# A change to a kernel

A Trainium2 kernel in raw Bass. Each change is traced through the code before it is run; then its result is given, and at the end why.

## The inputs

From the reference program:

~~~python
kernel_name = 'mk_vit_tower_d1_tok_img768_r4_71fe2c'
~~~

The reference program's inputs, by name, type and shape:

~~~text
x: float32 [16, 3, 128, 128]
L0_tok_patch_w: float32 [192, 3, 16, 16]
L0_tok_patch_b: float32 [192]
L0_tok_ln_g: float32 [192]
L0_tok_ln_b: float32 [192]
L0_tok_qkv_w: float32 [192, 576]
L0_tok_qkv_b: float32 [576]
L0_tok_proj_w: float32 [192, 192]
L0_tok_proj_b: float32 [192]
L0_tok_ff1_w: float32 [192, 768]
L0_tok_ff1_b: float32 [768]
L0_tok_ff2_w: float32 [768, 192]
L0_tok_ff2_b: float32 [192]
L0_attn_w_in: float32 [576, 192]
L0_attn_w_out: float32 [192, 192]
L0_ffn_w_fc: float32 [768, 192]
L0_ffn_b_fc: float32 [768]
L0_ffn_w_proj: float32 [192, 768]
L0_ffn_b_proj: float32 [192]
L0_ffn_alpha_e: float32 [3]
L0_ffn_alpha_r: float32 [3]
~~~

## The kernel

This version passes the check below. Parts that the changes do not touch are left out, as marked.

~~~python
from contextlib import ExitStack
import concourse.bass as bass
from concourse import mybir
ALU = mybir.AluOpType
ACT = mybir.ActivationFunctionType
AX = mybir.AxisListType
F32 = mybir.dt.float32
F16 = mybir.dt.float16
BF16 = mybir.dt.bfloat16
ABSMAX = bass.bass_isa.ReduceOp.absmax
B, C, IMG, PATCH = 16, 3, 128, 16
D, F, HEADS = 192, 768, 12
GRID = IMG // PATCH
WIN = GRID * GRID
T = B * WIN
DH = D // HEADS
TILES = T // 128
DUOS = TILES // 2
HALVES = 2
HALF = T // HALVES
HT = HALF // 128
CH = D // 2
CHUNKS = 2
KP = C * PATCH * PATCH // 128
FM = F // 128
PAIRS = HEADS // 2
PPC = PAIRS // CHUNKS
LN_EPS = 1e-5
QMAX = 127.0
TINY = 1e-8
BANKS = 8
MAGIC = 1.5 * 2.0 ** 23
MIXES = 9
# ... lines 34 to 38 left out
I16 = mybir.dt.int16
ROWS = ["patch_b", "ln_g", "ln_b", "v_b", "proj_b", "ff2_b", "ffn_b_proj"]
def task_list():
# ... lines 42 to 48 left out
    def qkv(h):
# ... lines 50 to 53 left out
    t += stack("xT", 0) + ff1("ff1", 0) + stack("xT", 1) + ff1("ff1", 1) + ff2(0) + qkv(0)[:4]
    t += [("mixA", i) for i in range(4)] + [("mixB", i) for i in range(3)] + [("mixC",)] + qkv(0)[4:]
    def score(h, g):
        return [("sc", h, g), ("sc", h, g + 1)]
    t += score(0, 0) + ff2(1)[:1] + score(0, 2) + ff2(1)[1:] + score(0, 4) + qkv(1)
    def contexts(h):
        return [("ov", u) for u in (2 * h, 2 * h + 1)]
    def projected(h):
        return [("oT", h, c) for c in range(CHUNKS)] + [("proj", u) for u in (2 * h, 2 * h + 1)]
    t += per_pair("pt", 0) + score(1, 0) + contexts(0) + score(1, 2) + score(1, 4) + projected(0)
    t += per_pair("pt", 1) + contexts(1) + projected(1)
    t += stack("x2T", 0) + ff1("ff1b", 0) + stack("x2T", 1) + ff1("ff1b", 1)
    t += [("ff2b", u) for u in range(DUOS)]
    def raw_qkv(h):
        return ([("aT", h, c) for c in range(CHUNKS)] + [("aq", h, c) for c in range(CHUNKS)]
                + [("ak", h, c) for c in range(CHUNKS)] + [("av", 2 * h), ("av", 2 * h + 1)])
    t += raw_qkv(0) + raw_qkv(1)
# ... lines 71 to 89 stand in the diff
    with ExitStack() as ctx:
        def sb(name, shape, dt=F32):
            return ctx.enter_context(nc.sbuf_tensor(name, shape, dt))
        sems = {}
        def sem(name):
            sems[name] = ctx.enter_context(nc.semaphore(name))
            return sems[name]
        banks = [ctx.enter_context(nc.psum_tensor(f"bank{i}", [128, 512], F32)) for i in range(BANKS)]
        x_sb = sb("x_sb", [128, TILES, KP * 128])
# ... lines 99 to 117 left out
        wout_q = sb("wout_q", [CH, CHUNKS, D], F16)
# ... lines 119 to 130 left out
        magic = sb("magic", [128, 1])
# ... lines 132 to 136 left out
        x1p = sb("x1p", [128, TILES, D])
        x2 = sb("x2", [128, TILES, D])
        x3 = x1
        stats = sb("stats", [128, TILES, 6])
        mv = sb("mv", [128, TILES, 2])
        var_eps = sb("var_eps", [128, TILES])
        rstd = sb("rstd", [128, TILES])
        xt = sb("xt", [128, 3, T], F16)
        hh = sb("hh", [128, 2, FM, T], F16)
# ... lines 146 to 149 left out
        vd = sb("vd", [128, B, PAIRS, VW])
        sx = x_sb[:, :, :].rearrange("p t n -> p (t n)")
        S = sx[:, 0:HEADS * 512].rearrange("p (i n) -> p i n", n=512)
        pt = sb("pt", [128, PAIRS, 512])
        ot = yt
# ... lines 155 to 161 stand in the diff
        rinv = sb("rinv", [128, HEADS, 8])
        def split_tokens(buf16):
            return buf16[:, 0:2 * TILES * D].rearrange("p (t z n) -> p t z n", z=2, n=D)
        vd16 = vd[:].bitcast(F16).rearrange("p b g d -> p (b g d)")
        xs_b = split_tokens(vd16)
        g32 = pt
        xn = xr
        qr, kr = yt, qt
        vr = x2
        km16 = km.bitcast(BF16).rearrange("p c j t -> p (c j t)")
        xs_a = split_tokens(km_all[:].bitcast(F16).rearrange("p c j t -> p (c j t)"))
        qi = km16[:, 0:2 * T].rearrange("p (c t) -> p c t", c=CHUNKS)
        ki = km16[:, 2 * T:6 * T].rearrange("p (c j t) -> p c j t", c=CHUNKS, j=2)
        ci = km.bitcast(F16).rearrange("p c j t -> p (c j t)")[:, 6 * T:8 * T].rearrange("p (c t) -> p c t", c=CHUNKS)
        vdi = ff1_hl[:].bitcast(BF16).rearrange("p z c n -> p (z c n)").rearrange("p (b g d) -> p b g d", g=PAIRS, d=2 * DH)
        pb = hh[:].bitcast(BF16).rearrange("p z m t -> p (z m t)")[:, 0:HEADS * 512].rearrange("p (i n) -> p i n", n=512)
        s16 = hh[:].bitcast(I16).rearrange("p z m t -> p (z m t)")[:, 0:HEADS * 512].rearrange("p (i n) -> p i n", n=512)
        int16s = hh[:].bitcast(I16).rearrange("p z m t -> p (z m t)")[:, HEADS * 512:]
        q16 = int16s[0:CH, 0:2 * T].rearrange("p (c t) -> p c t", c=CHUNKS)
# ... lines 181 to 187 stand in the diff
        pti = pt[:, :, :].bitcast(BF16).rearrange("p a (c n) -> p (a c) n", n=512)
        xi = vd16[:, 0:TILES * D].rearrange("p (t n) -> p t n", n=D)
        xiT = vd16[:, 2 * TILES * D:2 * TILES * D + CHUNKS * T].rearrange("p (c t) -> p c t", c=CHUNKS)[0:CH]
        amc = sb("amc", [128, 64])
        amg = sb("amg", [128, 24])
        sca = sb("sca", [128, 32])
# ... lines 194 to 196 left out
        rq = yt[:].bitcast(F16).rearrange("p c t -> p (c t)")[:, 0:2 * T].rearrange("p (c t) -> p c t", c=CHUNKS)
        bstat = sb("bstat", [CH, CHUNKS, HALVES, 6])
# ... lines 199 to 202 left out
        for n in ["const", "mix", "rows", "cols", "wp", "ff1", "ff2", "qkv", "proj", "win", "wout", "wfc", "wpj", "out"]:
            sem("dma_" + n)
        dma_x = [sem(f"dma_x{t}") for t in range(TILES)]
        task_done = sem("task_done")
        for n in ["table_in", "vd_zero", "vdi_zero", "xr_ready", "mv_ready", "rstd_ready", "x1_ready", "x1p_ready", "xt_ready",
                  "x1g_ready", "x1hi_ready", "xs1_ready", "xs2_ready", "xs3_ready", "xn_ready", "xhi_ready", "xn3_ready", "wscale_ready",
                  "x2scale_ready", "pm_ready", "whi_ready", "ff1w_ready", "ff2w_ready", "fcw_ready", "g_ready",
                  "hhi_ready", "h_ready", "yt0_ready", "yt1_ready", "qt0_ready", "qt1_ready", "km0_ready", "km1_ready",
# ... lines 211 to 217 stand in the diff
                  "dve_step", "pool_step"]:
            sem(n)
        s = sems
        Cn.clear()
        def score_drained(h, g):
# ... lines 223 to 226 left out
        def drained(name):
            k, a, b = (name + (0, 0))[:3]
            two = CHUNKS * a + b + 1
            return {
# ... lines 231 to 233 left out
                "ov": ("on_ready", a + 1), "oT": ("ot_ready", two), "proj": ("x2_ready", a + 1),
# ... lines 235 to 242 left out
        def full(eng, *name):
            eng.wait_ge(task_done, TASK[name] + 1)
            return banks[TASK[name] % BANKS]
        def bc(ap, n):
            return ap.unsqueeze(2).to_broadcast([ap.shape[0], ap.shape[1], n])
        def over(ap, n):
            return ap.unsqueeze(1).to_broadcast([ap.shape[0], n, ap.shape[1]])
        def half(h):
            return slice(h * HALF, (h + 1) * HALF)
        block = ctx.enter_context(nc.Block())
        @block.sync
        def _(sp):
# ... lines 255 to 272 left out
            sp.wait_ge(s["dma_out"], 16 * DUOS)
        @block.gpsimd
        def _(pool):
            step = [0]
            def link(ins):
                step[0] += 1
                ins.then_inc(s["pool_step"], 1)
                pool.wait_ge(s["pool_step"], step[0])
# ... lines 281 to 287 left out
            for j in range(2):
                pool.memset(vd[WIN * j:WIN * j + WIN, :, :, 2 * DH + j:2 * DH + j + 1], 1.0).then_inc(s["vd_zero"], 1)
# ... lines 290 to 296 left out
            def across_partitions(name):
                a, b = COLUMNS[name]
                pool.wait_ge(s["amax_part"], REDUCTION[name])
                pool.partition_all_reduce(amg[:, a:b], amc[:, a:b], 128, ABSMAX).then_inc(s["amax_all"], 1)
# ... lines 301 to 303 left out
            for u in (2, 3):
                a = slice(2 * u, 2 * u + 2)
                pool.wait_ge(s["x1g_ready"], u - 1)
                pool.tensor_tensor(x1[:, a, :], x1[:, a, :], over(row["ln_b"], 2), ALU.add).then_inc(s["x1_ready"], 1)
            across_partitions("w2")
            for u in range(DUOS):
                a = slice(2 * u, 2 * u + 2)
                pool.wait_ge(s["x1_ready"], u + 1)
                pool.tensor_tensor(x1p[:, a, :], x1[:, a, :], over(row["proj_b"], 2), ALU.add).then_inc(s["x1p_ready"], 1)
            across_partitions("win")
            across_partitions("mix")
            for h in range(HALVES):
                for n, g in enumerate(POOL_PAIRS):
                    i = PAIRS * h + g
                    pool.wait_ge(s["rmax_ready"], len(POOL_PAIRS) * h + n + 1)
                    v = S[:, i, :].rearrange("p (a k) -> p a k", k=WIN)
                    pool.tensor_tensor(v, v, bc(rmax[:, i, :], WIN), ALU.subtract).then_inc(s["psub_ready"], 1)
            for h in range(HALVES):
                across_partitions(f"x2_{h}")
                for u in (2 * h, 2 * h + 1):
                    a = slice(2 * u, 2 * u + 2)
                    pool.tensor_tensor(x1p[:, a, :], x2[:, a, :], over(row["ff2_b"], 2),
                                       ALU.add).then_inc(s["x2f_ready"], 1)
# ... lines 327 to 346 stand in the diff
                pool.wait_ge(s["xiT_ready"], h + 1)
                for c in range(CHUNKS):
                    pool.tensor_scalar(xqs[:, c, half(h)], xiT[:, c, half(h)], sca[0:CH, 30:31], 0.0,
                                       ALU.mult, ALU.add).then_inc(s["xqs_ready"], 1)
            pool.wait_ge(s["bve_ready"], 1)
            pool.tensor_tensor(brs[:], bve[:], neghalf[0:CH, 0:CHUNKS], ALU.pow).then_inc(s["brs_ready"], 1)
            across_partitions("bn")
            layer_norm_rstd(2 * TILES)
            for u in range(DUOS):
# ... lines 356 to 358 left out
                pool.tensor_tensor(x1p[:, a, :], x3[:, a, :], over(b1_row[:], 2), ALU.add).then_inc(s["x4b_ready"], 1)
        @block.scalar
        def _(act):
# ... lines 362 to 364 left out
            act.dma_start(mix_sb[:], mix).then_inc(s["dma_mix"], 16)
            def table(func):
                act.activation(table_out[:], table_in[:], func)
            act.wait_ge(s["table_in"], 1)
            table(ACT.Gelu_apprx_tanh)
            def stacked(stage, h):
                bank = full(act, stage, h, 0)
                act.activation(xt[:, 1:3, half(h)], bank[:, :].bitcast(F16).rearrange("p (z t) -> p z t", z=2),
                               ACT.Copy).then_inc(s["xt_ready"], 1)
                bank = full(act, stage, h, 1)
                act.activation(xt[:, 0, half(h)], bank[:, 0:HALF // 2].bitcast(F16), ACT.Copy).then_inc(s["xt_ready"], 1)
            gelus = [0]
            def gelu(stage, h, bias, scale, up, between=lambda m: None, after=lambda: None):
                def high(n):
                    act.wait_ge(s["g_ready"], n + 1)
                    act.activation(hh[:, 0, n % FM, half(h)], g32[:, n % PAIRS, :], ACT.Identity,
                                   scale=up).then_inc(s["hhi_ready"], 1)
                for m in range(FM):
# ... lines 383 to 387 left out
                    act.activation(g32[:, n % PAIRS, :], bank[:, :], ACT.Gelu_apprx_tanh,
                                   bias=bias[:, m:m + 1], scale=scale).then_inc(s["g_ready"], 1)
# ... lines 390 to 394 left out
            def high_weights(hl, w, scale):
                act.activation(hl[:, 0], w, ACT.Identity, scale=scale).then_inc(s["whi_ready"], 1)
            def high_input(xs, src, u):
                act.activation(xs[:, 2 * u:2 * u + 2, 0, :], src[:, 2 * u:2 * u + 2, :],
                               ACT.Copy).then_inc(s["xhi_ready"], 1)
            def feed_forward_out(h):
                bank = full(act, "ff2", h, 1)
                act.activation(yt[:, 1, half(h)], bank[0:CH, :], ACT.Identity, bias=cols_sb[0:CH, 13:14],
                               scale=pw[0:CH, 13:14]).then_inc(s["yt1_ready"], 1)
            def qk_out(h):
                bank = full(act, "q", h, 1)
                act.activation(qt[:, 1, half(h)], bank[0:CH, :], ACT.Identity, bias=qk_bias[:, 0:1],
                               scale=DH ** -0.5).then_inc(s["qt1_ready"], 1)
                bank = full(act, "k", h, 1)
                for j in range(2):
                    ins = act.activation(km[:, 1, j, half(h)], bank[0:CH, :], ACT.Identity,
                                         bias=qk_bias[:, 1 + j:2 + j], scale=const_sb[0:CH, 128 + j:129 + j])
                ins.then_inc(s["km1_ready"], 1)
            def copy_score(h, g):
                bank = full(act, "sc", h, g)
                act.activation(S[:, PAIRS * h + g, :], bank[:, :], ACT.Copy).then_inc(s["sc_copied"], 1)
            def exponentials(h, pairs):
                for g in pairs:
# ... lines 418 to 423 left out
                    act.activation(v, v, ACT.Exp).then_inc(s["exp_ready"], 1)
            def transposed_out(h):
                for g in range(PAIRS):
                    bank = full(act, "pt", h, g)
                    act.activation(pts[h][:, g, :], bank[:, :], ACT.Copy).then_inc(s["pt_ready"], 1)
            def context_out(h):
                for c in range(CHUNKS):
                    bank = full(act, "oT", h, c)
                    act.activation(ot[:, c, half(h)], bank[0:CH, :], ACT.Copy).then_inc(s["ot_ready"], 1)
# ... lines 433 to 435 left out
            def first_input(u):
                act.wait_ge(s["x1_ready"], u + 1)
                act.activation(xs_a[:, 2 * u:2 * u + 2, 0, :], x1[:, 2 * u:2 * u + 2, :], ACT.Identity,
                               scale=pw[:, 19:20]).then_inc(s["x1hi_ready"], 1)
# ... lines 440 to 454 left out
            act.activation(wout16, wout_sb[:], ACT.Identity, scale=sca[0:CH, 3:4]).then_inc(s["wint_ready"], 1)
# ... lines 456 to 489 left out
            for h in range(HALVES):
                bank = full(act, "aT", h, 0)
                act.activation(xt[:, 1:3, half(h)], bank[:, :].bitcast(F16).rearrange("p (z t) -> p z t", z=2),
                               ACT.Copy).then_inc(s["aT_ready"], 1)
                bank = full(act, "aT", h, 1)
                act.activation(xt[:, 0, half(h)], bank[:, 0:HALF // 2].bitcast(F16), ACT.Copy).then_inc(s["aT_ready"], 1)
# ... lines 496 to 498 left out
                for c in range(CHUNKS):
                    bank = full(act, "aq", h, c)
                    act.activation(qr[:, c, half(h)], bank[0:CH, :], ACT.Copy).then_inc(s["araw_ready"], 1)
                for c in range(CHUNKS):
                    bank = full(act, "ak", h, c)
                    act.activation(kr[:, c, half(h)], bank[0:CH, :], ACT.Copy).then_inc(s["araw_ready"], 1)
                for u in (2 * h, 2 * h + 1):
                    bank = full(act, "av", u)
# ... lines 507 to 545 stand in the diff
                    bank = banks[TASK[("y", h, c)] % BANKS]
                    act.activation(y16[:, c, half(h)], bank[0:CH, :], ACT.Identity,
                                   scale=sca[0:CH, 27:28]).then_inc(s["yr_ready"], 1)
            act.wait_ge(s["nb_ready"], 1)
            act.activation(xqs[:, 1, :], xqs[:, 1, :], ACT.Identity, bias=nbias[:, 1:2],
                           scale=brs[:, 1:2]).then_inc(s["rn_ready"], 1)
# ... lines 552 to 561 stand in the diff
        @block.vector
        def _(dve):
            step = [0]
            def link(ins):
                step[0] += 1
                ins.then_inc(s["dve_step"], 1)
                dve.wait_ge(s["dve_step"], step[0])
            def mark(ins):
                step[0] += 1
                ins.then_inc(s["dve_step"], 1)
                return step[0]
            def need(n):
                dve.wait_ge(s["dve_step"], n)
            def duo(ap, u):
                return ap[:, 2 * u:2 * u + 2, :]
            def stats_of(src, u):
                for t in (2 * u, 2 * u + 1):
                    n = mark(dve.bn_stats(stats[:, t, :], src[:, t, :]))
# ... lines 580 to 596 left out
            def first_norm(u):
                link(normalise(x1, xr, u, 0))
                ins = dve.tensor_tensor(duo(x1, u), duo(x1, u), over(row["ln_g"], 2), ALU.mult)
                if u < 2:
                    link(ins)
                    dve.tensor_tensor(duo(x1, u), duo(x1, u), over(row["ln_b"], 2), ALU.add).then_inc(s["x1_ready"], 1)
                else:
                    ins.then_inc(s["x1g_ready"], 1)
            def first_low(u):
                dve.wait_ge(s["x1hi_ready"], u + 1)
                dve.scalar_tensor_tensor(out=xs_a[:, 2 * u:2 * u + 2, 1, :], in0=duo(x1, u), scalar=pw[:, 19:20],
                                         in1=xs_a[:, 2 * u:2 * u + 2, 0, :], op0=ALU.mult,
                                         op1=ALU.subtract).then_inc(s["xs1_ready"], 1)
            def split_input(xs, src, u, scale, signal):
                hi, lo = xs[:, 2 * u:2 * u + 2, 0, :], xs[:, 2 * u:2 * u + 2, 1, :]
                if scale is None:
                    dve.tensor_tensor(lo, duo(src, u), hi, ALU.subtract).then_inc(s[signal], 1)
                else:
                    link(dve.tensor_scalar(hi, duo(src, u), scale, None, ALU.mult))
                    dve.scalar_tensor_tensor(out=lo, in0=duo(src, u), scalar=scale, in1=hi, op0=ALU.mult,
                                             op1=ALU.subtract).then_inc(s[signal], 1)
            whi = [0]
            def low_weights(hl, w, scale, signal):
                whi[0] += 1
                dve.wait_ge(s["whi_ready"], whi[0])
                dve.scalar_tensor_tensor(out=hl[:, 1], in0=w, scalar=scale, in1=hl[:, 0], op0=ALU.mult,
                                         op1=ALU.subtract).then_inc(s[signal], 1)
# ... lines 624 to 631 left out
            def split_hidden(up):
                def low(n, ready):
# ... lines 634 to 638 left out
                    dve.scalar_tensor_tensor(out=hh[:, 1, m, half(h)], in0=g32[:, n % PAIRS, :], scalar=up,
                                             in1=hh[:, 0, m, half(h)], op0=ALU.mult,
                                             op1=ALU.subtract).then_inc(s["h_ready"], 1)
                ready = 0
                for m in range(FM):
# ... lines 644 to 651 left out
                    ready = now
                low(n, ready)
            def patch_out(u):
                bank = full(dve, "patch", u)
                dve.tensor_tensor(duo(xr, u), bank[:, 0:2 * D].rearrange("p (t n) -> p t n", t=2),
                                  over(row["patch_b"], 2), ALU.add).then_inc(s["xr_ready"], 1)
# ... lines 658 to 673 left out
            dve.tensor_reduce(amc[:, 12:13], wide_in[:], AX.XY, ALU.max,
                              apply_absolute_value=True).then_inc(s["amax_part"], 1)
            first_norm(0)
            patch_out(1)
            dve.wait_ge(s["amax_all"], REDUCTION["w1"])
# ... lines 679 to 691 left out
            dve.tensor_reduce(amc[:, 14:15], wide_out[:], AX.XY, ALU.max,
                              apply_absolute_value=True).then_inc(s["amax_part"], 1)
            first_low(2)
            first_low(3)
            dve.wait_ge(s["amax_all"], REDUCTION["w2"])
# ... lines 697 to 705 left out
            dve.tensor_reduce(amc[0:CH, 1:2], wout_sb[:], AX.XY, ALU.max,
                              apply_absolute_value=True).then_inc(s["amax_part"], 1)
            def feed_forward_out(h):
                bank = full(dve, "ff2", h, 0)
                dve.tensor_scalar(yt[:, 0, half(h)], bank[0:CH, :], pw[0:CH, 13:14], cols_sb[0:CH, 12:13],
                                  ALU.mult, ALU.add).then_inc(s["yt0_ready"], 1)
            def qk_out(h):
                bank = full(dve, "q", h, 0)
                dve.tensor_scalar(qt[:, 0, half(h)], bank[0:CH, :], cols_sb[0:CH, 14:15], DH ** -0.5,
                                  ALU.add, ALU.mult).then_inc(s["qt0_ready"], 1)
# ... lines 716 to 720 left out
            def values_out(h):
                for u in (2 * h, 2 * h + 1):
                    bank = full(dve, "v", u)
                    vb = row["v_b"].rearrange("p (g j d) -> p g j d", g=PAIRS, j=2)
                    src = bank[:, 0:2 * D].rearrange("p (t g j d) -> p t g j d", t=2, g=PAIRS, j=2)
                    for b in range(2):
                        for j in range(2):
                            p, q = slice(64 * b, 64 * b + 64), slice(64 * j, 64 * j + 64)
                            bias = vb[p, :, j, :].unsqueeze(1).to_broadcast([64, 2, PAIRS, DH])
                            dst = vd[q, 4 * u + b:4 * u + 4:2, :, DH * j:DH * j + DH]
                            ins = dve.tensor_tensor(dst, src[p, :, :, j, :], bias, ALU.add)
                    ins.then_inc(s["vd_ready"], 1)
            def scores_out(h, pairs):
                ready = {}
                def rows(g, src):
                    return src.rearrange("p (a k) -> p a k", k=WIN)
                def subtract(g):
# ... lines 738 to 740 left out
                    dve.tensor_tensor(rows(g, S[:, i, :]), rows(g, bank[:, :]), bc(rmax[:, i, :], WIN),
                                      ALU.subtract).then_inc(s["sub_ready"], 1)
                for g in pairs:
                    i = PAIRS * h + g
                    bank = full(dve, "sc", h, g)
                    if g in POOL_PAIRS:
                        dve.wait_ge(s["sc_copied"], score_drained(h, g)[1])
                        dve.tensor_reduce(rmax[:, i, :], rows(g, S[:, i, :]), AX.X, ALU.max).then_inc(s["rmax_ready"], 1)
# ... lines 749 to 777 left out
            dve.wait_ge(s["amax_all"], REDUCTION["win"])
            link(dve.tensor_scalar(sca[:, 0:2], amg[:, 0:2], TINY, 1.0 / QMAX, ALU.max, ALU.mult))
            dve.reciprocal(sca[:, 2:4], sca[:, 0:2]).then_inc(s["wqs_ready"], 1)
# ... lines 781 to 783 left out
            dve.tensor_copy(wout_q[:], wout16).then_inc(s["wq_ready"], 1)
# ... lines 785 to 804 left out
            dve.tensor_reduce(amc[:, 18:19], b0_col[:], AX.X, ALU.max, apply_absolute_value=True).then_inc(s["amax_part"], 1)
            feed_forward_out(1)
            scores_out(0, (2, 3))
            dve.wait_ge(s["amax_all"], REDUCTION["mix"])
# ... lines 809 to 818 left out
            def projection_out(h):
                for u in (2 * h, 2 * h + 1):
                    bank = full(dve, "proj", u)
                    dve.wait_ge(s["x1p_ready"], u + 1)
                    dve.tensor_tensor(duo(x2, u), bank[:, 0:2 * D].rearrange("p (t n) -> p t n", t=2), duo(x1p, u),
                                      ALU.add).then_inc(s["x2_ready"], 1)
                dve.wait_ge(s["x2_ready"], 2 * h + 2)
                dve.tensor_reduce(amc[:, 19 + h:20 + h], x2[:, 4 * h:4 * h + 4, :], AX.XY, ALU.max,
                                  apply_absolute_value=True).then_inc(s["amax_part"], 1)
            def split_second(h):
                dve.wait_ge(s["amax_all"], REDUCTION[f"x2_{h}"])
# ... lines 830 to 848 left out
            def norm(u, base, signal):
                normalise(xn, x3, u, base).then_inc(s[signal], 1)
            def low_input(u, done):
                dve.wait_ge(s["xhi_ready"], done + u + 1)
                split_input(xs_b, xn, u, None, "xs3_ready")
            def raw_maxima(h):
                for c in range(CHUNKS):
                    dve.wait_ge(s["araw_ready"], 6 * h + c + 1)
                    dve.tensor_reduce(amc[0:CH, 24 + 2 * h + c:25 + 2 * h + c], qr[:, c, half(h)], AX.X, ALU.max,
                                      apply_absolute_value=True)
                for c in range(CHUNKS):
                    dve.wait_ge(s["araw_ready"], 6 * h + 2 + c + 1)
                    dve.tensor_reduce(amc[0:CH, 28 + 2 * h + c:29 + 2 * h + c], kr[:, c, half(h)], AX.X, ALU.max,
                                      apply_absolute_value=True)
                for u in (2 * h, 2 * h + 1):
                    dve.wait_ge(s["araw_ready"], 6 * h + 4 + u % 2 + 1)
                    n = mark(dve.tensor_reduce(amc[:, 32 + u:33 + u], duo(vr, u), AX.XY, ALU.max,
                                               apply_absolute_value=True))
                return n
            def second_sum(u):
                a = 25 + 6 * (u // 2)
                bank = full(dve, "ff2b", u)
                dve.wait_ge(s["x2f_ready"], u + 1)
                dve.scalar_tensor_tensor(out=duo(x3, u), in0=bank[:, 0:2 * D].rearrange("p (t n) -> p t n", t=2),
                                         scalar=pw[:, a:a + 1], in1=duo(x1p, u), op0=ALU.mult,
                                         op1=ALU.add).then_inc(s["x3_ready"], 1)
                dve.wait_ge(s["x3_ready"], u + 1)
                stats_of(x3, u)
            for h in range(HALVES):
                for u in (2 * h, 2 * h + 1):
                    second_sum(u)
                for u in (2 * h, 2 * h + 1):
                    norm(u, DUOS, "xn_ready")
# ... lines 882 to 890 stand in the diff
            link(dve.reciprocal(sca[:, 9:12], sca[:, 4:7]))
            dve.tensor_scalar(sca[:, 9:12], sca[:, 9:12], sca[:, 0:1], None, ALU.mult).then_inc(s["scale_ready"], 1)
            dve.wait_ge(s["scale_ready"], 1)
            for h in range(HALVES):
                link(dve.tensor_scalar(k16[:, :, half(h)], kr[:, :, half(h)], sca[0:CH, 10:11], None, ALU.mult))
                for j in range(2):
                    dve.tensor_scalar(ki[:, :, j, half(h)], k16[:, :, half(h)], const_sb[0:CH, 128 + j:129 + j], None,
                                      ALU.mult)
                dve.wait_ge(s["q16_ready"], h + 1)
                dve.tensor_copy(qi[:, :, half(h)], q16[:, :, half(h)]).then_inc(s["qi_ready"], 1)
            link(dve.tensor_scalar(sca[:, 14:15], sca[:, 4:5], sca[:, 5:6], DH ** -0.5, ALU.mult, ALU.mult))
            def rows_of(i, n=1):
                return S[:, i:i + n, :].rearrange("p i (a k) -> p i a k", k=WIN)
            for i in range(0, HEADS, 2):
                dve.wait_ge(s["s_raw"], i + 2)
                n = mark(dve.tensor_reduce(amc[:, 36 + i // 2:37 + i // 2], S[:, i:i + 2, :], AX.XY, ALU.max,
                                           apply_absolute_value=True))
# ... lines 908 to 939 stand in the diff
                    n = mark(dve.tensor_reduce(rsum[:, j, :], S[:, j, :].rearrange("p (a k) -> p a k", k=WIN),
                                               AX.X, ALU.add))
            need(n)
            link(dve.reciprocal(rinv[:], rsum[:]))
            dve.tensor_reduce(amc[:, 7:8], rinv[:], AX.XY, ALU.max).then_inc(s["amax_part"], 1)
            def value_integers(b):
                src = v16.rearrange("p t (g j d) -> p t g j d", g=PAIRS, j=2)
                dst = vdi.rearrange("p (t b) g (j d) -> p t b g j d", b=2, j=2)
                for j in range(2):
                    p, q = slice(64 * b, 64 * b + 64), slice(64 * j, 64 * j + 64)
                    ins = dve.tensor_copy(dst[q, :, b, :, j, :], src[p, :, :, j, :])
                return ins
            dve.wait_ge(s["vdi_zero"], 1)
            dve.wait_ge(s["v16_ready"], 1)
            value_integers(0)
            value_integers(1).then_inc(s["vi_ready"], 1)
            dve.wait_ge(s["amax_all"], REDUCTION["prob"])
            link(dve.tensor_scalar(sca[:, 18:19], amg[:, 7:8], TINY, 1.0 / QMAX, ALU.max, ALU.mult))
            link(dve.reciprocal(sca[:, 19:20], sca[:, 18:19]))
            dve.tensor_scalar(rinv[:], rinv[:], sca[:, 19:20], None, ALU.mult).then_inc(s["s_rinv"], 1)
            dve.wait_ge(s["s_rinv"], 1)
            def probabilities_out(i):
                bank = full(dve, "ap", i // PAIRS, i % PAIRS)
                dve.tensor_scalar(pti[:, i, :], bank[:, 0:256].bitcast(BF16), 128.0, None,
                                  ALU.subtract).then_inc(s["pti_ready"], 1)
# ... lines 965 to 970 stand in the diff
            link(dve.tensor_scalar(sca[:, 20:21], sca[:, 18:19], sca[:, 6:7], None, ALU.mult))
            for i in range(HEADS - 4, HEADS):
                probabilities_out(i)
            def scale_from(name, col, base, factor):
                dve.wait_ge(s["amax_all"], REDUCTION[name])
                k = COLUMNS[name][0]
                link(dve.tensor_scalar(sca[:, col:col + 1], amg[:, k:k + 1], sca[:, base:base + 1], None, ALU.mult))
                link(dve.tensor_scalar(sca[:, col:col + 1], sca[:, col:col + 1], TINY, 1.0 / QMAX, ALU.max, ALU.mult))
                link(dve.reciprocal(sca[:, 31:32], sca[:, col:col + 1]))
                return dve.tensor_scalar(sca[:, factor:factor + 1], sca[:, 31:32], sca[:, base:base + 1], None, ALU.mult)
            def bank_maxima(stage, col, out):
                for n in range(4):
                    bank = full(dve, stage, n // 2, n % 2)
                    k = mark(dve.tensor_reduce(amc[0:CH, col + n:col + n + 1], bank[0:CH, :], AX.X, ALU.max,
                                               apply_absolute_value=True))
# ... lines 986 to 992 stand in the diff
                bank = banks[TASK[("ao", h, 1)] % BANKS]
                dve.tensor_scalar(c16[:, 1, half(h)], bank[0:CH, :], sca[0:CH, 22:23], None,
                                  ALU.mult).then_inc(s["ao1_ready"], 1)
# ... lines 996 to 1006 stand in the diff
            dve.tensor_scalar(sca[:, 30:31], sca[:, 13:14], sca[:, 31:32], None, ALU.mult).then_inc(s["scale_ready"], 1)
            link(dve.tensor_scalar(sca[:, 26:27], sca[:, 31:32], sca[:, 31:32], LN_EPS, ALU.mult, ALU.mult))
            for h in range(HALVES):
                for c in range(CHUNKS):
                    n = 2 * h + c + 1
                    v = xqs[:, c, half(h)]
                    dve.wait_ge(s["yr_ready"], n)
                    dve.wait_ge(s["xqs_ready"], n)
                    link(dve.tensor_tensor(v, y16[:, c, half(h)], v, ALU.add))
                    k = mark(dve.bn_stats(bstat[:, c, h, :], v))
            need(k)
            for c in range(CHUNKS):
                k = mark(dve.bn_aggr(bmv[:, c, :], bstat[:, c, :, :].rearrange("p h n -> p (h n)")))
            need(k)
            dve.tensor_scalar(bve[:], bmv[:, :, 1], sca[0:CH, 26:27], None, ALU.add).then_inc(s["bve_ready"], 1)
# ... lines 1022 to 1025 left out
            for c in range(CHUNKS):
                if c:
                    dve.wait_ge(s["rn_ready"], 1)
                k = mark(dve.tensor_reduce(amc[0:CH, 56 + c:57 + c], xqs[:, c, :], AX.X, ALU.max,
                                           apply_absolute_value=True))
            need(k)
            dve.tensor_reduce(amc[:, 10:11], amc[:, 56:58], AX.X, ALU.max).then_inc(s["amax_part"], 1)
            dve.wait_ge(s["amax_all"], REDUCTION["bn"])
            link(dve.tensor_scalar(sca[:, 28:29], amg[:, 10:11], TINY, 1.0 / QMAX, ALU.max, ALU.mult))
            dve.reciprocal(sca[:, 29:30], sca[:, 28:29]).then_inc(s["scale_ready"], 1)
            dve.wait_ge(s["scale_ready"], 6)
# ... lines 1037 to 1039 left out
            dve.tensor_copy(rq[:, 1, :], r16[:, 1, :]).then_inc(s["rnq_ready"], 1)
            def third_sum(u):
                bank = full(dve, "back", u)
                dve.scalar_tensor_tensor(out=duo(x3, u), in0=bank[:, 0:D].bitcast(F16).rearrange("p (t n) -> p t n", t=2),
                                         scalar=sca[:, 28:29], in1=duo(x3, u), op0=ALU.mult,
# ... lines 1045 to 1057 stand in the diff
                bank = full(dve, "ff2c", u)
                dve.wait_ge(s["x4b_ready"], u + 1)
                dve.scalar_tensor_tensor(out=duo(xr, u), in0=bank[:, 0:2 * D].rearrange("p (t n) -> p t n", t=2),
                                         scalar=pm[:, 9:10], in1=duo(x1p, u), op0=ALU.mult,
                                         op1=ALU.add).then_inc(s["out_ready"], 1)
        @block.tensor
        def _(pe):
# ... lines 1065 to 1088 left out
            def to_features(stage, key, w, rhs, h, m0, width):
                bank = begin(*key)
                for c in range(CHUNKS):
                    ins = pe.matmul(bank[0:width, :], w[:, c, m0:m0 + width], rhs[:, c, half(h)],
                                    start=c == 0, stop=c == CHUNKS - 1)
                end(ins)
# ... lines 1095 to 1113 left out
            def scores(stage, h, q, k, pairs=range(PAIRS)):
# ... lines 1115 to 1274 left out
            for h in range(HALVES):
                pe.wait_ge(s["qi_ready"], h + 1)
                scores("as", h, qi, ki)
            for h in range(HALVES):
# ... lines 1279 to 1281 left out
                    for i in range(HT):
                        ins = pe.transpose(bank[:, 128 * i:128 * i + 128],
                                           pb[:, PAIRS * h + g, 128 * i:128 * i + 128], eyeb[:])
                    end(ins)
            pe.wait_ge(s["vi_ready"], 1)
# ... lines 1287 to 1296 stand in the diff
                for c in range(CHUNKS):
                    for i in range(HT):
# ... lines 1299 to 1304 stand in the diff
                    for c in range(CHUNKS):
                        if u == 0 and i == 0:
                            pe.wait_ge(s["rnq_ready"], c + 1)
                        ins = pe.transpose(bank[:, D * i + CH * c:D * i + CH * c + CH],
                                           rq[:, c, 128 * (2 * u + i):128 * (2 * u + i) + 128], eye16[0:CH, 0:CH])
                end(ins)
            pe.wait_ge(s["fcw_ready"], 2)
            for h in range(HALVES):
# ... lines 1313 to 1316 left out
            for u in range(DUOS):
                pe.wait_ge(s["h_ready"], 4 * FM + FM * (u // 2 + 1))
                out_tokens("ff2c", u, pj_hl)
def _position_table():
    import numpy as np
    pos = np.arange(WIN, dtype=np.float32)[:, None]
# ... lines 1323 to 1336 left out
def kernel(**inputs):
# ... lines 1338 to 1351 left out
    mix = np.concatenate([hid, twice, inn, one, np.repeat(a["L0_ffn_alpha_e"], 3)[:, None],
                          np.tile(a["L0_ffn_alpha_r"], 3)[:, None]], 1)
    mix = np.concatenate([np.tile(mix, (3, 1)), np.repeat(np.eye(3, dtype=np.float32), MIXES, 0)], 1)
# ... lines 1355 to 1381 left out
~~~

## The check

Each version is built for the chip and then run in the instruction-level simulator with its race detector on. The run must end, and the outputs must be finite and agree with the reference within bounds. A version can fail by a data race, a semaphore race, a deadlock, NaN or inf, wrong values, a read of memory that it has not written, or a refusal by the build. The simulator fills memory that was never written with NaN and refuses most reads of bytes that still belong to an earlier tile.

## Change 1, to the kernel above

~~~diff
--- before.py
+++ after.py
@@ -71,19 +71,21 @@
     t += per_pair("as", 0) + per_pair("as", 1)
     t += per_pair("ap", 0) + per_pair("ap", 1)
     t += [("ao", h, c) for h in range(HALVES) for c in range(CHUNKS)]
+    t += [("xqT", h) for h in range(HALVES)]
     t += [("y", h, c) for h in range(HALVES) for c in range(CHUNKS)]
-    t += [("xqT", h) for h in range(HALVES)]
     t += [("back", u) for u in range(DUOS)]
     t += stack("cT", 0) + ff1("ff1c", 0) + stack("cT", 1) + ff1("ff1c", 1)
     t += [("ff2c", u) for u in range(DUOS)]
     return t
 TASKS = task_list()
 TASK = {name: n for n, name in enumerate(TASKS)}
-REDUCTIONS = ["w1", "w2", "win", "mix", "x2_0", "x2_1", "qkv", "scores", "prob", "ctx", "xn", "proj", "bn"]
+REDUCTIONS = ["w1", "w2", "win", "mix", "x2_0", "x2_1", "xn", "qkv", "scores", "prob", "ctx", "proj", "bn"]
 REDUCTION = {name: n + 1 for n, name in enumerate(REDUCTIONS)}
 COLUMNS = {"w1": (12, 14), "w2": (14, 15), "win": (0, 2), "mix": (16, 19), "x2_0": (19, 20), "x2_1": (20, 21), "xn": (5, 6),
            "qkv": (2, 5), "scores": (6, 7), "prob": (7, 8), "ctx": (8, 9), "proj": (9, 10), "bn": (10, 11)}
 POOL_PAIRS = (2, 5)
+POOL_SCORES = [i for i in range(HEADS) if i % 3]
+DVE_SCORES = [i for i in range(HEADS) if i % 3 == 0]
 VW = 2 * DH + 2
 def build_tower(nc, x, patch_w, consts, mix, rows, cols, ff1_w, ff2_w, qkv_w, proj_w,
                 w_in, w_out, w_fc, w_proj, out):
@@ -155,7 +157,7 @@
         otok = xr
         pts = [pt, S[:, 0:PAIRS, :]]
         rmax = sb("rmax", [128, HEADS, 8])
-        rmax16 = sb("rmax16", [128, HEADS, 8], I16)
+        rmax_magic = sb("rmax_magic", [128, HEADS, 8])
         rsum = sb("rsum", [128, HEADS, 8])
         osum = sb("osum", [128, DUOS, 2 * PAIRS, 2])
         nbias = sb("nbias", [CH, CHUNKS])
@@ -181,7 +183,7 @@
         k16 = int16s[0:CH, 2 * T:4 * T].rearrange("p (c t) -> p c t", c=CHUNKS)
         v16 = int16s[:, 4 * T:4 * T + TILES * D].rearrange("p (t n) -> p t n", n=D)
         c16, y16, r16 = q16, k16, q16
-        xi16 = v16
+        xi16 = int16s[:, 0:TILES * D].rearrange("p (t n) -> p t n", n=D)
         spare = S[:, PAIRS:, :].bitcast(I16).rearrange("p i n -> p (i n)")
         win16 = spare[:, 0:2 * 3 * D].rearrange("p (c n) -> p c n", c=2)
         wout16 = spare[0:CH, 2 * 3 * D:2 * 3 * D + CHUNKS * D].rearrange("p (c n) -> p c n", c=2)
@@ -211,7 +213,7 @@
                   "kb_ready", "vd_ready", "mixa_ready", "mix_ready", "wqs_ready", "wint_ready", "wq_ready",
                   "sub_ready", "sc_copied", "rmax_ready", "psub_ready", "exp_ready", "pt_ready", "on_ready",
                   "ot_ready", "x2_ready", "x2f_ready", "x3_ready", "aT_ready", "araw_ready", "amax_part", "amax_all",
-                  "scale_ready", "xscale_ready", "q16_ready", "v16_ready", "qi_ready", "vi_ready", "s_raw", "rmaxq_ready", "s_scaled", "s_sub",
+                  "scale_ready", "xscale_ready", "q16_ready", "v16_ready", "qi_ready", "vi_ready", "s_raw", "raw_rmax_ready", "rmaxq_ready", "xi16_ready", "s_scaled", "s_sub",
                   "s_psub", "s_exp", "s_rinv", "s_prob", "s_pprob", "s_pb", "pti_ready", "ao0_ready",
                   "ao1_ready", "ci_ready", "xi_ready", "xiT_ready", "xqs_ready", "yr_ready", "bve_ready",
                   "brs_ready", "nb_ready", "rn_ready", "r16_ready", "rnq_ready", "x4_ready", "x4b_ready", "out_ready",
@@ -327,20 +329,27 @@
             layer_norm_rstd(TILES)
             pool.wait_ge(task_done, TASK[("ff1b", 1, FM - 1)] + 1)
             pool.memset(ff1_hl[:].bitcast(F32), 0.0).then_inc(s["vdi_zero"], 1)
+            across_partitions("xn")
             across_partitions("qkv")
             across_partitions("scores")
-            for i in range(1, HEADS, 2):
-                pool.wait_ge(s["rmaxq_ready"], i // 2 + 1)
-                pool.wait_ge(s["s_scaled"], i // 2 + 1)
-                v = S[:, i, :].rearrange("p (a k) -> p a k", k=WIN)
-                pool.tensor_tensor(v, v, bc(rmax[:, i, :], WIN), ALU.subtract).then_inc(s["s_psub"], 1)
+            pool.wait_ge(s["scale_ready"], 2)
+            for n in range(0, HEADS, 4):
+                pool.wait_ge(s["raw_rmax_ready"], n // 2 + 2)
+                link(pool.tensor_scalar(rmax_magic[:, n:n + 4, :], rmax[:, n:n + 4, :], sca[:, 15:16], MAGIC,
+                                        ALU.mult, ALU.add))
+                pool.tensor_scalar(rmax[:, n:n + 4, :], rmax_magic[:, n:n + 4, :], MAGIC, None,
+                                   ALU.subtract).then_inc(s["rmaxq_ready"], 1)
+                for i in range(n, n + 4):
+                    if i in POOL_SCORES:
+                        pool.wait_ge(s["s_scaled"], POOL_SCORES.index(i) + 1)
+                        v = S[:, i, :].rearrange("p (a k) -> p a k", k=WIN)
+                        pool.tensor_tensor(v, v, bc(rmax_magic[:, i, :], WIN), ALU.subtract).then_inc(s["s_psub"], 1)
             across_partitions("prob")
             pool.wait_ge(s["s_rinv"], 1)
             for i in range(0, HEADS, 2):
                 v = S[:, i, :].rearrange("p (a k) -> p a k", k=WIN)
                 pool.tensor_tensor(v, v, bc(rinv[:, i, :], WIN), ALU.mult).then_inc(s["s_pprob"], 1)
             across_partitions("ctx")
-            across_partitions("xn")
             across_partitions("proj")
             pool.wait_ge(s["scale_ready"], 5)
             for h in range(HALVES):
@@ -507,39 +516,46 @@
                     act.activation(vr[:, 2 * u:2 * u + 2, :],
                                    bank[:, 0:2 * D].rearrange("p (t n) -> p t n", t=2),
                                    ACT.Copy).then_inc(s["araw_ready"], 1)
+            table(ACT.Exp)
             act.wait_ge(s["scale_ready"], 1)
             for h in range(HALVES):
                 act.activation(q16[:, :, half(h)], qr[:, :, half(h)], ACT.Identity,
                                scale=sca[0:CH, 9:10]).then_inc(s["q16_ready"], 1)
-            table(ACT.Exp)
             for i in range(HEADS):
                 bank = full(act, "as", i // PAIRS, i % PAIRS)
                 act.activation(S[:, i, :], bank[:, :], ACT.Copy).then_inc(s["s_raw"], 1)
-                if i == 2:
-                    act.activation(v16, vr[:, :, :], ACT.Identity, scale=sca[:, 11:12]).then_inc(s["v16_ready"], 1)
+            act.activation(v16, vr[:, :, :], ACT.Identity, scale=sca[:, 11:12]).then_inc(s["v16_ready"], 1)
             def scaled(i):
-                act.wait_ge(s["rmaxq_ready"], i // 2 + 1)
-                act.activation(S[:, i, :], S[:, i, :], ACT.Identity, bias=magic[:, :],
-                               scale=sca[:, 15:16]).then_inc(s["s_scaled"], 1)
+                if i in POOL_SCORES:
+                    act.wait_ge(s["raw_rmax_ready"], i // 2 + 1)
+                    act.activation(S[:, i, :], S[:, i, :], ACT.Identity, bias=magic[:, :],
+                                   scale=sca[:, 15:16]).then_inc(s["s_scaled"], 1)
             scaled(1)
-            scaled(3)
-            for j in range(HEADS):
-                act.wait_ge(s["s_psub" if j % 2 else "s_sub"], j // 2 + 1)
-                act.activation(S[:, j, :], (S if j % 2 else s16)[:, j, :], ACT.Exp, scale=sca[:, 16:17]).then_inc(s["s_exp"], 1)
-                if j % 2 == 0 and j + 5 < HEADS:
-                    scaled(j + 5)
+            scaled(2)
+            for i in range(HEADS):
+                if i + 3 < HEADS:
+                    scaled(i + 3)
+                if i in POOL_SCORES:
+                    act.wait_ge(s["s_psub"], POOL_SCORES.index(i) + 1)
+                    src = S
+                else:
+                    act.wait_ge(s["s_sub"], DVE_SCORES.index(i) + 1)
+                    src = s16
+                act.activation(S[:, i, :], src[:, i, :], ACT.Exp, scale=sca[:, 16:17]).then_inc(s["s_exp"], 1)
+            act.wait_ge(s["xscale_ready"], 1)
+            act.activation(xi16, xn[:, :, :], ACT.Identity, scale=sca[:, 12:13]).then_inc(s["xi16_ready"], 1)
             for i in range(HEADS):
                 act.wait_ge(s["s_prob" if i % 2 else "s_pprob"], i // 2 + 1)
                 act.activation(pb[:, i, :], S[:, i, :], ACT.Identity, bias=m128[:, :]).then_inc(s["s_pb"], 1)
+            for h in range(HALVES):
+                bank = full(act, "xqT", h)
+                act.activation(xiT[:, :, half(h)], bank[0:CH, :].bitcast(F16).rearrange("p (c t) -> p c t", c=CHUNKS),
+                               ACT.Copy).then_inc(s["xiT_ready"], 1)
             act.wait_ge(s["scale_ready"], 4)
             for h in range(HALVES):
                 bank = banks[TASK[("ao", h, 0)] % BANKS]
                 act.activation(c16[:, 0, half(h)], bank[0:CH, :], ACT.Identity,
                                scale=sca[0:CH, 22:23]).then_inc(s["ao0_ready"], 1)
-            for h in range(HALVES):
-                bank = full(act, "xqT", h)
-                act.activation(xiT[:, :, half(h)], bank[0:CH, :].bitcast(F16).rearrange("p (c t) -> p c t", c=CHUNKS),
-                               ACT.Copy).then_inc(s["xiT_ready"], 1)
             act.wait_ge(s["scale_ready"], 5)
             for h in range(HALVES):
                 for c in range(CHUNKS):
@@ -552,10 +568,14 @@
             table(ACT.Gelu_apprx_tanh)
             act.wait_ge(s["scale_ready"], 6)
             act.activation(r16[:, 1, :], xqs[:, 1, :], ACT.Identity, scale=sca[0:CH, 29:30]).then_inc(s["r16_ready"], 1)
-            for u in range(DUOS):
+            def third_input(u):
                 act.wait_ge(s["xn3_ready"], u + 1)
                 high_input(xs_b, xn, u)
+            for u in (0, 1):
+                third_input(u)
             stacked("cT", 0)
+            for u in (2, 3):
+                third_input(u)
             for h in range(HALVES):
                 gelu("ff1c", h, b0_col, pm[:, 6:7], pm[:, 5:6],
                      after=lambda: stacked("cT", 1) if h == 0 else None)
@@ -882,9 +902,13 @@
                 for u in (2 * h, 2 * h + 1):
                     low_input(u, 0)
             raw_maxima(0)
+            dve.tensor_reduce(amc[:, 5:6], xn[:], AX.XY, ALU.max, apply_absolute_value=True).then_inc(s["amax_part"], 1)
             need(raw_maxima(1))
             dve.tensor_reduce(amc[:, 2:5], amc[:, 24:36].rearrange("p (a k) -> p a k", k=4), AX.X,
                               ALU.max).then_inc(s["amax_part"], 1)
+            dve.wait_ge(s["amax_all"], REDUCTION["xn"])
+            link(dve.tensor_scalar(sca[:, 13:14], amg[:, 5:6], TINY, 1.0 / QMAX, ALU.max, ALU.mult))
+            dve.reciprocal(sca[:, 12:13], sca[:, 13:14]).then_inc(s["xscale_ready"], 1)
             dve.wait_ge(s["amax_all"], REDUCTION["qkv"])
             link(dve.tensor_scalar(sca[:, 4:7], amg[:, 2:5], sca[:, 0:1], None, ALU.mult))
             link(dve.tensor_scalar(sca[:, 4:7], sca[:, 4:7], TINY, 1.0 / QMAX, ALU.max, ALU.mult))
@@ -908,32 +932,24 @@
             need(n)
             dve.tensor_reduce(amc[:, 6:7], amc[:, 36:42], AX.X, ALU.max).then_inc(s["amax_part"], 1)
             def row_maxima(i):
-                return mark(dve.tensor_reduce(rmax[:, i:i + 2, :], rows_of(i, 2), AX.X, ALU.max))
-            def rounded_maxima(i, ready):
-                need(ready)
-                link(dve.tensor_scalar(rmax16[:, i:i + 2, :], rmax[:, i:i + 2, :], sca[:, 15:16], None, ALU.mult))
-                dve.tensor_copy(rmax[:, i, :], rmax16[:, i, :])
-                dve.tensor_scalar(rmax[:, i + 1, :], rmax16[:, i + 1, :], MAGIC, None, ALU.add).then_inc(s["rmaxq_ready"], 1)
-            ready = {i: row_maxima(i) for i in (0, 2)}
+                dve.tensor_reduce(rmax[:, i:i + 2, :], rows_of(i, 2), AX.X, ALU.max).then_inc(s["raw_rmax_ready"], 1)
+            row_maxima(0)
+            row_maxima(2)
             dve.wait_ge(s["amax_all"], REDUCTION["scores"])
             link(dve.tensor_scalar(sca[:, 16:17], amg[:, 6:7], sca[:, 14:15], None, ALU.mult))
             link(dve.tensor_scalar(sca[:, 16:17], sca[:, 16:17], TINY, 1.0 / QMAX, ALU.max, ALU.mult))
             link(dve.reciprocal(sca[:, 17:18], sca[:, 16:17]))
             dve.tensor_scalar(sca[:, 15:16], sca[:, 17:18], sca[:, 14:15], None, ALU.mult).then_inc(s["scale_ready"], 1)
             dve.wait_ge(s["scale_ready"], 2)
-            for i in (0, 2):
-                rounded_maxima(i, ready[i])
             for i in range(HEADS + 3):
-                if i % 2 == 0 and i < HEADS:
-                    dve.wait_ge(s["rmaxq_ready"], i // 2 + 1)
+                if i % 2 == 0 and i + 4 < HEADS:
+                    row_maxima(i + 4)
+                if i in DVE_SCORES:
+                    dve.wait_ge(s["rmaxq_ready"], i // 4 + 1)
                     dve.scalar_tensor_tensor(out=s16[:, i, :].rearrange("p (a k) -> p a k", k=WIN),
                                              in0=S[:, i, :].rearrange("p (a k) -> p a k", k=WIN),
                                              scalar=sca[:, 15:16], in1=bc(rmax[:, i, :], WIN), op0=ALU.mult,
                                              op1=ALU.subtract).then_inc(s["s_sub"], 1)
-                    if i + 4 < HEADS:
-                        ready[i + 4] = row_maxima(i + 4)
-                if i % 2 == 1 and i + 3 < HEADS:
-                    rounded_maxima(i + 3, ready[i + 3])
                 if i >= 3:
                     j = i - 3
                     dve.wait_ge(s["s_exp"], j + 1)
@@ -965,6 +981,9 @@
             for i in range(1, HEADS, 2):
                 v = S[:, i, :].rearrange("p (a k) -> p a k", k=WIN)
                 dve.tensor_tensor(v, v, bc(rinv[:, i, :], WIN), ALU.mult).then_inc(s["s_prob"], 1)
+                if i == 5:
+                    dve.wait_ge(s["xi16_ready"], 1)
+                    dve.tensor_copy(xi, xi16).then_inc(s["xi_ready"], 1)
                 if i >= 5:
                     probabilities_out(i - 5)
                     probabilities_out(i - 4)
@@ -986,7 +1005,6 @@
                 need(k)
                 dve.tensor_reduce(amc[:, out:out + 1], amc[:, col:col + 4], AX.X, ALU.max).then_inc(s["amax_part"], 1)
             bank_maxima("ao", 48, 8)
-            dve.tensor_reduce(amc[:, 5:6], xn[:], AX.XY, ALU.max, apply_absolute_value=True).then_inc(s["amax_part"], 1)
             scale_from("ctx", 21, 20, 22).then_inc(s["scale_ready"], 2)
             dve.wait_ge(s["scale_ready"], 4)
             for h in range(HALVES):
@@ -996,11 +1014,6 @@
                 dve.wait_ge(s["ao0_ready"], h + 1)
                 dve.wait_ge(s["ao1_ready"], h + 1)
                 dve.tensor_copy(ci[:, :, half(h)], c16[:, :, half(h)]).then_inc(s["ci_ready"], 1)
-            dve.wait_ge(s["amax_all"], REDUCTION["xn"])
-            link(dve.tensor_scalar(sca[:, 13:14], amg[:, 5:6], TINY, 1.0 / QMAX, ALU.max, ALU.mult))
-            link(dve.reciprocal(sca[:, 12:13], sca[:, 13:14]))
-            link(dve.tensor_scalar(xi16, xn[:], sca[:, 12:13], None, ALU.mult))
-            dve.tensor_copy(xi, xi16).then_inc(s["xi_ready"], 1)
             link(dve.tensor_scalar(sca[:, 24:25], sca[:, 21:22], sca[:, 1:2], None, ALU.mult))
             bank_maxima("y", 52, 9)
             link(scale_from("proj", 25, 24, 27))
@@ -1045,13 +1058,13 @@
                                          op1=ALU.add).then_inc(s["x4_ready"], 1)
                 dve.wait_ge(s["x4_ready"], u + 1)
                 stats_of(x3, u)
-            for u in range(DUOS + 2):
-                if u < DUOS:
+            for h in range(HALVES):
+                for u in (2 * h, 2 * h + 1):
                     third_sum(u)
-                if 1 <= u <= DUOS:
-                    norm(u - 1, 2 * DUOS, "xn3_ready")
-                if u >= 2:
-                    low_input(u - 2, DUOS)
+                for u in (2 * h, 2 * h + 1):
+                    norm(u, 2 * DUOS, "xn3_ready")
+                for u in (2 * h, 2 * h + 1):
+                    low_input(u, DUOS)
             split_hidden(pm[:, 5:6])
             split_hidden(pm[:, 5:6])
             for u in range(DUOS):
@@ -1287,10 +1300,6 @@
             for h in range(HALVES):
                 pe.wait_ge(s["pti_ready"], PAIRS * (h + 1))
                 contexts("ao", h, vdi, pti, PAIRS * h)
-            for h in range(HALVES):
-                pe.wait_ge(s["ci_ready"], h + 1)
-                for c in range(CHUNKS):
-                    to_features("y", ("y", h, c), wout_q, ci, h, CH * c, CH)
             pe.wait_ge(s["xi_ready"], 1)
             for h in range(HALVES):
                 bank = begin("xqT", h)[0:CH, :].bitcast(F16)
@@ -1299,6 +1308,10 @@
                         ins = pe.transpose(bank[:, HALF * c + 128 * i:HALF * c + 128 * i + 128],
                                            xi[:, HT * h + i, CH * c:CH * c + CH], eye16[:])
                 end(ins)
+            for h in range(HALVES):
+                pe.wait_ge(s["ci_ready"], h + 1)
+                for c in range(CHUNKS):
+                    to_features("y", ("y", h, c), wout_q, ci, h, CH * c, CH)
             for u in range(DUOS):
                 bank = begin("back", u)[:, 0:D].bitcast(F16)
                 for i in range(2):
~~~

### Trace

1. The diff, in order.
 - `task_list`: the two `xqT` tasks move ahead of the four `y` tasks, which changes their PSUM banks. `REDUCTIONS` moves `xn` ahead of `qkv`. `POOL_SCORES` = 1,2,4,5,7,8,10,11 and `DVE_SCORES` = 0,3,6,9 are new.
 - `rmax16` (I16) goes and `rmax_magic` (F32) comes. `xi16` moves from `v16` to `int16s[:, 0:1536]`.
 - New semaphores: `raw_rmax_ready`, `xi16_ready`.
 - Pool: `across_partitions("xn")` moves earlier. Pool now rounds the maxima and subtracts for `POOL_SCORES`.
 - ACT: the table load moves, `v16` follows the score copies, `scaled`/exp is rewritten, the `xi16` activation is new, the `xiT` copies move ahead of `c16`, and `third_input` is split around `stacked("cT", 0)`.
 - DVE: the `xn` maximum and scale move earlier, `row_maxima` increments a semaphore, `rounded_maxima` goes, and the `xi` copy moves into the probability loop. The third-norm loop is regrouped.
 - PE: `xqT` is emitted before `y`.

2. Task order. With `ao` at n..n+3, `xqT` takes n+4, n+5, `y` takes n+6..n+9 and `back` takes n+10..n+13. PE emits in that order. With 8 banks, `y(1,0)` and `y(1,1)` reuse the banks of `ao(0,0)` and `ao(0,1)`. Those are read into `c16` by `ao0_ready`/`ao1_ready`, and `ci_ready` needs both for each half; PE waits `ci_ready` 2 before `y(1,·)`. `xqT` reuses `ap` banks, and PE waited for `pti_ready` 12 at `ao`. The body of `begin` is left out, but the printed waits already order these bank reuses.

3. Reduction order. Is `amax_part` still matched? After `x2_1` (6), DVE issues the `xn` reduce (7), then the `qkv` reduce (8). Pool calls `xn` and then `qkv`, with `REDUCTION` 7 and 8. Columns 5:6 and 2:5 are disjoint. The `xn` reduce follows `low_input` for all four duos. Each of those waits on `xhi_ready`, which ACT raises after reading finished `xn` tiles. The counts agree.

4. `xi16` at `int16s[:, 0:1536]`. It overlaps `q16`/`c16` (elements 0:2048) and stops short of `k16` (2048:4096). DVE read the old `q16` for `qi`; PE waited on `qi_ready`, and ACT waited on those score tasks before writing `xi16`. Later `c16[:, 0]` is written by ACT after `full(act, "xqT", h)`, hence after `xi_ready`; `c16[:, 1]` is written by DVE long after its own copy, with completed links between. The scale is covered by `act.wait_ge(s["xscale_ready"], 1)`, raised by the reciprocal into `sca[:, 12:13]`. No overlap is left open.

5. Writing `xi` earlier. It lies in `vd16[:, 0:1536]`, shared with `xs_b`, which the `aT` transposes read. The `as` tasks came after them on PE and ACT drained those, so these reads are over by DVE's i = 5. Could that wait deadlock? ACT raises `xi16_ready` after the exp loop and before the `pb` loop, needing nothing from DVE's probability loop. Closed.

6. Pool's new rounding. For n = 0 it needs `raw_rmax_ready` 2, for 4 it needs 4, for 8 it needs 6. DVE gives 1 and 2 before the scale, then 3, 4, 5, 6 at i = 0, 2, 4, 6. DVE's own waits are `rmaxq_ready` 1 at i = 0 and 3, 2 at i = 6, 3 at i = 9; each needs only maxima already issued. `pool.wait_ge(s["scale_ready"], 2)` precedes the first use of `sca[:, 15:16]`, and `link` separates writing `rmax_magic` from reading it. Operands are SBUF only.

7. ACT's `scaled(i)`. The old wait was on `rmaxq_ready`, which DVE raised only after `dve.wait_ge(s["scale_ready"], 2)`. The new one is `act.wait_ge(s["raw_rmax_ready"], i // 2 + 1)`, and the activation still reads `scale=sca[:, 15:16]`. Does the new wait imply that column is written?
 - DVE order: `row_maxima(0)` gives 1, `row_maxima(2)` gives 2, then `dve.wait_ge(s["amax_all"], REDUCTION["scores"])`, three linked operations, and only then `dve.tensor_scalar(sca[:, 15:16], ...).then_inc(s["scale_ready"], 1)`.
 - `scaled(1)` needs 1 and `scaled(2)` needs 1+1 = 2. Both are met before that write.

8. Does another ACT wait order it? Going back on that queue: `v16`, the twelve `as` copies (waiting on `task_done`), `q16`, then `act.wait_ge(s["scale_ready"], 1)`. The value 1 comes from the `sca[:, 9:12]` write. The whole stretch is printed, and no wait for 2 stands in it. `s_sub` and `s_psub` come later, at the exp for i = 0 and i = 1; they cover `scaled(5)` onward, and `scaled(4)`, which follows exp 0's `s_sub` wait, but not the first two. PE's `as` tasks depend on `qi_ready`, not on the score scale.

9. Timing. Between `raw_rmax_ready` 2 and the write stand a Pool all-reduce and four DVE operations. ACT's `v16` activation (1536 elements) can overlap the DVE maxima, after which `scaled(1)` may start at once. The Trainium skill's overview says engines run in parallel and meet only through semaphores, so the ACT read and the DVE write of `sca[:, 15:16]` have no order. If the read comes first, it takes a scale that this pass has not yet produced, and S entries 1 and 2 are spoiled in place; the column could then hold NaN.

10. Remaining places. Scaling S in place does not collide with the maxima: `raw_rmax_ready` covers each pair's read, and the earlier amax reads precede it on DVE. In the third norm, ACT takes duos 0 and 1, then `stacked("cT", 0)`, then 2 and 3, while DVE does sums, norms and lows by halves; PE's first `cT` stack needs only the first two duos. No cycle shows there.

11. Weighing. Slots, counts and bank order hold. The one open fault is that `scaled(1)` and `scaled(2)` read `sca[:, 15:16]` with no ordering against its DVE write. That holds on every schedule as a missing order, and the detector looks for exactly this. A NaN from an unwritten column is a possible alternative face of the same fault. The forecast is a data race on that scale column.

Verdict before the run: it fails with a data race (chance of passing: 4 in 100).

### Result

The version read memory that it had not written, or went out of bounds.

~~~text
RuntimeError: Attempt to read data for sbuf tensor sca (id: 63) accessed memory that's uninitialized
~~~

## Trying a fix

Steps 7 to 9 found this fault. The message's tensor `sca` (its id is 63) is the scale operand of `scaled(1)` or `scaled(2)`: column 15:16 was still unwritten when ACT read it. ACT needs `scale_ready` 2 once, before both calls.

~~~diff
--- before.py
+++ after.py
@@ -531,4 +531,5 @@
                     act.activation(S[:, i, :], S[:, i, :], ACT.Identity, bias=magic[:, :],
                                    scale=sca[:, 15:16]).then_inc(s["s_scaled"], 1)
+            act.wait_ge(s["scale_ready"], 2)
             scaled(1)
             scaled(2)
~~~

The count 2 is raised by the write of `sca[:, 15:16]` itself, so both early calls and all later ones are ordered after it. That write needs only the twelve `s_raw` copies, issued earlier on ACT, and Pool's reduction, so no cycle arises. DVE waits for 2 before raising the count again. The remaining risk is a second fault in the moved buffers or the left-out bank waits, which the early stop could have hidden. Chance of passing: 87 in 100.

The patched version passed the check.

The pass confirms that the missing order was the fault and the check finds no second one behind it; the patched version was not run on a chip. The patch is a cure: the wait holds ACT only until the scale that both calls read exists, so no useful overlap and no part of the change is lost. The forecast's "only" leaves out the DVE wait on `q16_ready`, also raised earlier on ACT. No other printed place needs mending.

## Why change 1 failed

The rule comes from the check's own statement: a version can fail by a read of memory that it has not written. In the kernel before the change, `scaled` waited on `rmaxq_ready`, which DVE raised only after `dve.wait_ge(s["scale_ready"], 2)`, so the column was written before ACT read it.

A chip could be harmed too (not run). The Trainium skill's architecture page says engines synchronise only through semaphores and calls unsynchronised access to the same memory a real hazard. ACT could scale S entries 1 and 2 by stale bytes.

The trace in hindsight. Steps 7 and 8 hold on a recount, and the passing run of the patched version bears them out.

Step 11 went wrong in naming the first failure. Step 9 had rightly spoken of a column that "could then hold NaN", but step 11 ranked the unwritten read as "a possible alternative face". It assumed that the race detector would speak first.

Step 9's own timing pointed elsewhere, though its count is off: between `raw_rmax_ready` 2 and the write stand three DVE operations, not four, and the Pool all-reduce may begin earlier, because its `amax_part` increment comes before `row_maxima(0)`. The only printed write of that column is `dve.tensor_scalar(sca[:, 15:16], ...)`. A read arriving ahead of the first write is an unwritten read, which the check lists as its own failure. The bank, slot and semaphore counts in steps 2 to 6 and 10 stand. Step 6 is false where it says that each `rmaxq_ready` wait "needs only maxima already issued": Pool's second and third roundings also stand behind its subtractions, which wait for `s_scaled` 2 and 5. ACT raises those counts without needing the later rounding, so there is still no cycle.

To carry over. When a wait is moved from a late semaphore to an earlier one, list every operand that the waiting instruction reads and check that the new increment, or another wait that stands before the read, follows each one's write. If the missing write is the operand's first, forecast an unwritten read as well as a race, and weigh which comes first by the work standing before the write.
